# A change to a kernel

A Trainium2 kernel in raw Bass for eight cores. Each change is traced through the code before it is run; then its result is given, and at the end why.

## The inputs

From the reference program:

~~~python
kernel_name = 'mk_conv_attn_hybrid_d2_conv_nchw256_r2_8dfcd2'
~~~

The reference program's inputs, by name, type and shape, before any split over the cores:

~~~text
x: float32 [16, 128, 32, 32]
L0_conv_key_v_input_reduction: float32 [16, 128, 32, 32]
L0_conv_Wq: float32 [256, 128]
L0_conv_gq: float32 [256]
L0_conv_bq: float32 [256]
L0_conv_mq: float32 [256]
L0_conv_vq: float32 [256]
L0_conv_Wkv: float32 [32, 128]
L0_conv_gkv: float32 [32]
L0_conv_bkv: float32 [32]
L0_conv_mkv: float32 [32]
L0_conv_vkv: float32 [32]
L0_conv_Wp: float32 [128, 256]
L0_conv_gp: float32 [128]
L0_conv_bp: float32 [128]
L0_conv_mp: float32 [128]
L0_conv_vp: float32 [128]
L1_attn_ln_a_g: float32 [4, 128]
L1_attn_ln_a_b: float32 [4, 128]
L1_attn_Wq: float32 [4, 128, 256]
L1_attn_Wk: float32 [4, 128, 256]
L1_attn_Wv: float32 [4, 128, 256]
L1_attn_Wg: float32 [4, 128, 24]
L1_attn_Wo: float32 [4, 256, 128]
L1_attn_ln_f_g: float32 [2, 128]
L1_attn_ln_f_b: float32 [2, 128]
L1_attn_W1: float32 [2, 128, 256]
L1_attn_b1: float32 [2, 256]
L1_attn_W2: float32 [2, 256, 128]
L1_attn_b2: float32 [2, 128]
L1_ffn_router_w: float32 [8, 128]
L1_ffn_w1: float32 [8, 128, 128]
L1_ffn_b1: float32 [8, 128]
L1_ffn_w2: float32 [8, 128, 128]
L1_ffn_b2: float32 [8, 128]
~~~

## The kernel

This version passes the check below. Parts that the changes do not touch are left out, as marked.

~~~python
from contextlib import ExitStack
import concourse.bass as bass
import concourse.mybir as mybir
import numpy as np
F32 = mybir.dt.float32
BF16 = mybir.dt.bfloat16
F32R = mybir.dt.float32r
U32 = mybir.dt.uint32
ALU = mybir.AluOpType
ACT = mybir.ActivationFunctionType
AX = mybir.AxisListType
P = 128
CORES = 8
BATCH, C, TOK = 16, 128, 1024
IMAGES = BATCH // CORES
H, DH = 8, 32
HD = H * DH
R = 4
NBLK = TOK // R
G = NBLK // P
T = G * R
HC = P // DH
CH = H // HC
LAYERS, FFNS = 4, 2
# ... lines 25 to 40 left out
FCOLS = FB2 + C
# ... lines 42 to 52 left out
def build(nc, x, constants, tri, iota8, nsa_w, ffn_w, conv_wq, conv_wp, conv_wkv, conv_bn,
          moe_w1, moe_w2, moe_rw, moe_b1, moe_b2, x1_store, out):
    ctx = ExitStack()
    with ctx:
# ... lines 57 to 63 left out
        ps = ctx.enter_context(nc.psum_tensor("ps", [P, 8, BANK], F32))
# ... lines 65 to 92 left out
        hn_head = sb("hn_head", [P, R, C])
# ... lines 94 to 109 left out
        vc = sb("vc", [P, G * HD])
        v_sel = sb("v_sel", [P, VSLOTS, BANK])
        x1s = [v_sel[:, 2 * b:2 * b + 2, :].rearrange("p s (t c) -> p (s t) c", c=C) for b in range(IMAGES)]
        xa = sb("xa", [P, IMAGES * T, C])
        stats = sb("stats", [P, IMAGES * T, 6])
        mv = sb("mv", [P, IMAGES * T, 2])
        veps = sb("veps", [P, IMAGES * T])
        rstd = sb("rstd", [P, IMAGES * T])
        hn = sb("hn", [P, T, C])
# ... lines 119 to 126 left out
        rstd_ready = sem("rstd_ready")
        normed = sem("normed")
        head_normed = sem("head_normed")
# ... lines 130 to 132 left out
        def moments(dve, src, tiles, slots, before):
            for t, m in zip(tiles, slots):
                nc.vector.bn_stats(stats[:, m, :], src[:, t, :]).then_inc(stats_ready, 1)
            for k, m in enumerate(slots):
                dve.wait_ge(stats_ready, before + k + 1)
                nc.vector.bn_aggr(mv[:, m, :], stats[:, m, :]).then_inc(moments_ready, 1)
# ... lines 139 to 155 left out
        with nc.Block() as block:
            @block.sync
            def _(sp):
                for dst, src in ((const[:], constants[:, 0:2 * P]), (mask_in, constants[:, C_MASK:C_MASK + HC * P]),
                                 (bn[:], conv_bn), (cwq_in, conv_wq.rearrange("(a p) c -> p a c", p=P)), (cwp_in, conv_wp),
                                 (cwkv_in, conv_wkv), (tri_in, tri), (iota[:], iota8), (xin, x[0])):
                    sp.dma_start(dst, src).then_inc(weights_in, 16)
                for dst, src in ((xins[1], x[1]), (w[:], nsa_w[:, 0:2, :]), (f_all[:], ffn_w), (mrw[:], moe_rw), (mb1[:], moe_b1), (mb2[:], moe_b2)):
                    sp.dma_start(dst, src).then_inc(layer_weights_in, 16)
# ... lines 165 to 199 left out
            def _(dve):
# ... lines 201 to 222 left out
                nc.vector.tensor_scalar(cwp_in, cwp_in, bn_inv[:, 2:3], None, ALU.mult).then_inc(folded, 1)
# ... lines 224 to 323 left out
        def conv_stage(b):
            xin, x1 = xins[b], x1s[b]
            with nc.Block() as block:
# ... lines 327 to 331 left out
                def _(dve):
# ... lines 333 to 345 left out
                    nc.vector.scalar_tensor_tensor(gsum[:, 1:2], gmv[:, 0:1], gmv[:, 0:1], gmv[:, 1:2],
                                                   ALU.mult, ALU.add).then_inc(gsum_ready, 1)
# ... lines 348 to 350 left out
                    nc.vector.scalar_tensor_tensor(gvar[:], gmom[:, 1:2], LN_EPS, gvar[:], ALU.add,
                                                   ALU.subtract).then_inc(gvar_ready, 1)
                    dve.wait_ge(grstd_ready, 1)
                    for g in range(G):
                        nc.vector.tensor_scalar(
                            yin[:, g * BANK:(g + 1) * BANK].rearrange("c (r n) -> c r n", r=R),
                            xin[:, g * BANK:(g + 1) * BANK].rearrange("c (n r) -> c r n", r=R),
                            gmom[:, 0:1], grstd[:, 0:1], ALU.subtract, ALU.mult).then_inc(y_ready, 1)
                    dve.wait_ge(kv_ready, 2)
                    nc.vector.tensor_reduce(kmax[:], kv_c[0:DH, :], AX.X, ALU.max, negate=True).then_inc(kmax_ready, 1)
                    for a in range(T // 2):
# ... lines 362 to 365 left out
                        nc.vector.tensor_tensor(
# ... lines 367 to 369 left out
                            ALU.subtract).then_inc(q_less, 1)
                    for a in range(T // 2):
# ... lines 372 to 377 left out
                        if a == T // 2 - 1:
                            dve.wait_ge(q_inverse, a + 1)
                            nc.vector.tensor_tensor(rows, rows, sums.unsqueeze(2).broadcast_to([P, 2 * H, DH]),
                                                    ALU.mult).then_inc(q_soft_last, 1)
# ... lines 382 to 390 left out
                    for g in range(G):
                        dve.wait_ge(rstd_ready, g + 1)
                        for t in HALVES[g]:
                            if b == 0:
                                nc.vector.tensor_scalar(hn[:, t, :], x1[:, t, :], mv[:, t, 0:1], rstd_both[:, 1, t:t + 1],
                                                        ALU.subtract, ALU.mult).then_inc(normed, 1)
                            nc.vector.tensor_scalar(xa[:, T * b + t, :], x1[:, t, :], mv[:, t, 0:1], rstd_both[:, 0, t:t + 1],
                                                    ALU.subtract, ALU.mult).then_inc(normed, 1)
                    dve.wait_ge(normed, (2 if b == 0 else 1) * T)
                @block.gpsimd
                def _(pool):
                    pool.wait_ge(gvar_ready, 1)
                    nc.gpsimd.tensor_tensor(grstd[:], gvar[:], minus_half[:, 0:1], ALU.pow).then_inc(grstd_ready, 1)
                    for a in range(T // 2 - 1):
# ... lines 405 to 407 left out
                        nc.gpsimd.tensor_tensor(rows, rows, qsum[:, two, :].rearrange("p t h -> p (t h)").unsqueeze(2)
                                                .broadcast_to([P, 2 * H, DH]), ALU.mult).then_inc(q_soft, 1)
                    for g in range(G):
# ... lines 411 to 416 left out
                        nc.gpsimd.tensor_tensor(rstd_both[:, :, some], var_both[:, :, some],
                                                minus_half[:].rearrange("p (a t) -> p a t", a=2)[:, :, some], ALU.pow).then_inc(rstd_ready, 1)
                @block.tensor
                def _(pe):
# ... lines 421 to 426 left out
                    for t in range(T):
                        dst = ps[:, 2 + t // 2, (t % 2) * HD:(t % 2 + 1) * HD]
# ... lines 429 to 459 left out
                    for g in range(G):
                        pe.wait_ge(att_ready, CH * (g + 1))
                        for r in range(R):
                            dst = ps[:, 2 + g, r * C:(r + 1) * C]
                            lo = g * BANK + r * P
                            for a in range(CH):
                                nc.tensor.matmul(dst, big_b[:, a, lo:lo + P], cwp[:, a, :], start=(a == 0), stop=False)
                            nc.tensor.matmul(dst, ones_rows[:], cbp[:], start=False, stop=False)
                            last = nc.tensor.matmul(
                                dst, xin[:, g * BANK:(g + 1) * BANK].rearrange("c (n r) -> c r n", r=R)[:, r, :],
# ... lines 470 to 583 left out
        GROUPS = IMAGES * G
# ... lines 585 to 594 left out
        SEGS = LAYERS * IMAGES * G
        PER = R * CH
        UNITS = SEGS * PER
        TILES = SEGS * R
        KBANK, XBANK, XBANKS = 2, 4, 4
# ... lines 600 to 610 left out
        def has_ffn(seg):
            return layer_of(seg) % (LAYERS // FFNS) == LAYERS // FFNS - 1
        def ffn_of(seg):
            return layer_of(seg) // (LAYERS // FFNS)
        FFN_SEGS = [k for k in range(LAYERS * IMAGES * G) if has_ffn(k)]
        def fht_side(seg):
            return (seg + 1) % G if seg + 1 < SEGS else seg % G
        def columns(g):
            return hT[:].rearrange("c (r n) -> c r n", r=R)[:, :, g * P:(g + 1) * P]
# ... lines 620 to 628 stand in the diff
        for k in range(SEGS):
            nxt = PER * (k + 1)
            last = k == SEGS - 1
            places = [(UNITS, LAST_TAIL + n) for n in range(len(TAIL))] if last else [(nxt + n, place) for n, place in TAIL]
            at(places[0], ("ot", k, 0), ("ot", k, 1))
            at(places[1], ("wo", k, 0))
            if has_ffn(k):
# ... lines 636 to 638 left out
                at(places[5], ("ff2", k, 0))
        at((BEFORE, 0), ("ht", 0, 0), ("qt", 0, 0), ("kc", 0, 0))
        at((BEFORE, 1), ("qt", 0, 1))
        at((BEFORE, 2), ("qk", 0, R - 1), ("vg", 0, R - 1), *[("qk", 0, r) for r in range(R - 1)])
        at((BEFORE, 3), *[("vg", 0, r) for r in range(R - 1)], ("vc", 0, 0))
        for k in range(1, SEGS):
            for (n, place), job in HEAD:
# ... lines 646 to 648 left out
        for s in range(UNITS + 1):
            now, parts = s < UNITS, range(unit(s)[1] + 1)
# ... lines 651 to 654 left out
        for n in range(len(TAIL)):
            X_ORDER = X_ORDER + jobs_at(UNITS, LAST_TAIL + n)
        X_USE = {key: n for n, key in enumerate(X_ORDER)}
# ... lines 658 to 660 left out
        X_AFTER = [used_before(n, bank) for n, bank in enumerate(X_BANK)]
        LAST_KV = [max([(name, k, r) for name in ("qk", "vg") for r in range(R)], key=X_USE.get) for k in range(SEGS)]
        def x_bank(key):
            return ps[:, X_BANK[X_USE[key]], :]
        DVE_KEYS = ("wo", "ff2")
        ACT_USE = {key: n for n, key in enumerate([key for key in X_ORDER if key[0] not in DVE_KEYS])}
        def evacuated(eng, key):
            if key[0] in DVE_KEYS:
                eng.wait_ge(xa_ready, UPDATES.index(key) + 1)
            else:
                eng.wait_ge(act_out, ACT_USE[key] + 1)
        def read_out(eng, key):
            evacuated(eng, key)
# ... lines 674 to 684 left out
        CHUNKS_BEFORE = [sum(unit(v)[1] + 1 for v in range(u)) for u in range(UNITS + 1)]
# ... lines 686 to 693 left out
        WEIGHTED = [sum(weight_steps(m) for m in range(n)) for n in range(TILES + 1)]
        def terms_count(tile):
            return R + tile % R + 2 + (tile % R == 0)
        TERMED = [sum(2 + (m % R == 0) for m in range(n)) for n in range(TILES + 1)]
        gathers = ps[:, KBANK:KBANK + 2, :].rearrange("p b (h j k d) -> p (b h) j k d", h=2, j=R, k=2)
        OWN_ORDER = (0, 1, BEFORE, 2, 3)
        OWN_JOBS = []
        for k in range(SEGS):
            g = k % G
            slot = 0
            for r in OWN_ORDER:
                t, n = R * g + max(r, 0), max(r, 0) + 1
                q = q_tok[:, t, :].rearrange("p (h d) -> p h d", h=H).unsqueeze(1).broadcast_to([P, n, H, DH])
                if r == BEFORE:
                    keys, dst = kv_prev[:, g, 0, :].rearrange("p (h d) -> p h d", h=H).unsqueeze(1), lw[:, t, :, 0].unsqueeze(1)
                else:
                    keys, dst = kv[:, g, 0:n, 0, :].rearrange("p j (h d) -> p j h d", h=H), lg[:, t, :, 0:n].rearrange("p h j -> p j h")
                OWN_JOBS.append((r, n, slot, q, keys, dst))
# ... lines 712 to 715 left out
        NORMS = [("head", k) for k in range(G, GROUPS)]
        for k in range(SEGS):
            if has_ffn(k):
                NORMS.append(("ffn", k))
            if k + GROUPS < SEGS:
                NORMS.append(("head", k + GROUPS))
        FFN_NORMS = [k for what, k in NORMS if what == "ffn"]
        HEAD_NORMS = list(range(G, SEGS))
        UPDATES = [key for key in X_ORDER if key[0] in ("wo", "ff2")]
        UPDATES_PER_TAIL = 2
        def slots_of(seg):
            first = R * (seg % GROUPS)
            return range(first, first + R)
        FINISH = [("channels", 0), ("up", 0, 0), ("up", 0, 1), ("logits", 0), ("gelu", 0, 0), ("gelu", 0, 1),
                  ("down", 0, 0), ("up", 0, 2), ("tail", 0), ("route", 0), ("tail", 1), ("share", 0), ("down", 0, 1), ("gelu", 0, 2),
                  ("norm_ffn",), ("bias", 0), ("up", 0, 3), ("tail", 2), ("add", 0, 0), ("tail", 3), ("tail", 4), ("gelu", 0, 3),
                  ("down", 0, 2), ("up", 0, 4), ("add", 0, 1), ("leaky",), ("down", 0, 3), ("up", 0, 5), ("gelu", 0, 4),
                  ("add", 0, 2), ("rows", 1), ("add", 0, 3), ("tail", 5), ("gelu", 0, 5), ("norm", 1), ("down", 0, 4), ("up", 0, 6),
# ... lines 734 to 736 left out
        for m in range(1, GROUPS):
            more = m + 1 < GROUPS
            meanwhile = {0: [("bias", m)], 1: [("out", m - 1)]}
            if more:
                meanwhile[0] = meanwhile[0] + [("rows", m + 1)]
                meanwhile.update({2: [("norm", m + 1)], 3: [("channels", m + 1)], 4: [("logits", m + 1)], 5: [("route", m + 1)],
                                6: [("share", m + 1)]})
            for e in range(EXPERTS):
                FINISH += [("down", m, e)] + meanwhile.get(e, []) + [("add", m, e)]
                coming = (m, e + 2) if e + 2 < EXPERTS else (m + 1, e + 2 - EXPERTS)
                if coming[0] < GROUPS:
                    FINISH += [("up", *coming), ("gelu", *coming)]
        FINISH.append(("out", GROUPS - 1))
# ... lines 750 to 752 left out
        CHANNEL_BANKS = (1,) + (ROWS_BANK,) * (GROUPS - 1)
        OUT_BANK = XBANK + 2
        def last_tail(n):
            return jobs_at(UNITS, LAST_TAIL + n)
        def hidden(seg):
            first = R * (seg % GROUPS)
            return xa[:, first:first + R, :].rearrange("p t c -> p (t c)")
        def by_gpsimd(u):
            return u // CH < TILES - 1
        def values_times_weights(engine, u):
            seg, g, r, a, t = unit(u)
            return engine.tensor_tensor(
                terms[:, u // CH % 2, a * P:(a + 1) * P, 0:R].rearrange("p (h d) j -> p h j d", h=HC),
                v_sel[:, u % VSLOTS, :].rearrange("p (h j d) -> p h j d", h=HC, j=R),
                pt[:, t, a * HC:(a + 1) * HC, R:2 * R].unsqueeze(3).broadcast_to([P, HC, R, DH]), ALU.mult)
# ... lines 768 to 774 left out
        def kv_half(seg, part, a):
            return kv_part[:, seg % G, part, a * HC:(a + 1) * HC, :].rearrange("p h (x d) -> p h x d", d=DH)
        def low_part(eng, engine, seg, a, ready):
            eng.wait_ge(high_ready, CH * seg + a + 1)
            engine.tensor_tensor(kv_half(seg, 1, a), kv_whole(seg, a), kv_half(seg, 0, a).bitcast(F32),
                                 ALU.subtract).then_inc(ready, 1)
        def layers():
            with nc.Block() as block:
                @block.sync
                def _(sp):
                    def next_weights(i):
                        filled(sp, ("wo", GROUPS * i + GROUPS - 1, 0))
                        sp.dma_start(w[:, i % 2], nsa_w[:, (i + 2) % LAYERS, :]).then_inc(w_loaded, 16)
                        sp.wait_ge(w_loaded, 16 * (i + 1))
                    for k in range(SEGS):
                        g = k % G
                        evacuated(sp, max([("qk", k, R - 1), ("vg", k, R - 1)], key=X_USE.get))
# ... lines 792 to 795 left out
                        if k % GROUPS == 1 and 1 <= k // GROUPS < LAYERS - 1:
                            next_weights(k // GROUPS - 1)
                    sp.wait_ge(own_ready, OWN_STEPS * SEGS)
# ... lines 799 to 801 left out
                    for b in range(IMAGES):
                        sp.wait_ge(kdot_ready, UNITS - PER * (IMAGES - 1 - b))
# ... lines 804 to 958 left out
                def _(pe):
# ... lines 960 to 964 left out
                    def project(key):
# ... lines 966 to 968 left out
                        if name in ("ht", "fht"):
                            if name == "fht":
                                pe.wait_ge(normed, R * (FFN_NORMS.index(seg) + 1))
                            elif seg >= G:
                                pe.wait_ge(head_normed, R * (HEAD_NORMS.index(seg) + 1))
# ... lines 974 to 1012 left out
                        elif name == "ff2":
                            pe.wait_ge(leaky_ready, CH * (FFN_SEGS.index(seg) + 1))
# ... lines 1015 to 1023 left out
                    def score_matmuls(u):
# ... lines 1025 to 1031 left out
                        for c in range(g + 1):
                            dst = score_banks(u)[:, c, :]
                            last = nc.tensor.matmul(dst.rearrange("p (h n) -> p h n", h=HC), qT[:, a, t * P:(t + 1) * P],
                                                    k_blocks[:, a, :, c * P:(c + 1) * P], start=True, stop=c < g)
                        last = nc.tensor.matmul(dst, identb[:], maskb[:], start=False, stop=True)
                        last.then_inc(s_ready, 1)
                    def gather(u):
                        seg, g, r, a, t = unit(u)
                        evacuated(pe, ("hot", u, g))
                        if gathered_whole(u):
                            evacuated(pe, LAST_KV[seg])
# ... lines 1043 to 1049 left out
                        for h in range(HC):
                            dst = ps[:, KBANK + h // 2, (h % 2) * 2 * P:(h % 2 + 1) * 2 * P]
                            for c in range(g + 1):
                                one = chunks(hot, u)[:, c, h * P:(h + 1) * P]
                                if c == g and gathered_whole(u):
                                    last = nc.tensor.matmul(dst, one.bitcast(F32),
# ... lines 1056 to 1058 left out
                                for part in range(PARTS):
                                    last = nc.tensor.matmul(dst, one, kv_part[:, c, part, a * HC + h, :],
                                                            start=(c == 0 and part == 0), stop=(c == g and part == PARTS - 1))
# ... lines 1062 to 1067 left out
                    for s in range(UNITS + 1):
                        seg, g, r, a, t = unit(s)
                        now = s < UNITS
                        ahead = s + 1 < UNITS
                        project_all(s, 0)
                        if s % CH == 0 and s:
                            dst = free(("pvt", s // CH - 1, 0))
                            evacuated(pe, ("pv", s - 1, 0))
                            for half in range(CH):
                                last = nc.tensor.transpose(dst[:, half * P:(half + 1) * P], pv_t[:, half, :], ident)
                            last.then_inc(x_full, 1)
                        if now:
                            for c in range(g + 1):
                                dst = free(("e", s, c))
                                pe.wait_ge(exp_ready, HC * (s + 1))
                                for h in range(HC):
                                    last = nc.tensor.transpose(dst[:, h * P:(h + 1) * P],
                                                               e_tok[:, s % 2, h, c * P:(c + 1) * P], ident)
                                last.then_inc(x_full, 1)
                            if ahead:
                                score_matmuls(s + 1)
                        project_all(s, 1)
                        if now:
                            if s % PER == 0:
                                evacuated(pe, ("vc", seg, 0))
                            evacuated(pe, ("e", s, g))
                            dst = free(("pv", s, 0))
                            for c in range(g + 1):
                                for h in range(HC):
                                    lo = c * HD + (a * HC + h) * DH
                                    last = nc.tensor.matmul(dst[h * DH:(h + 1) * DH, 0:P], vc[:, lo:lo + DH],
# ... lines 1099 to 1103 left out
                        if now:
                            for c in range(g + 1):
                                dst = free(("hot", s, c))
                                pe.wait_ge(hot0_ready, CHUNKS_BEFORE[s] + c + 1)
                                for before in range(c):
                                    nc.tensor.matmul(dst, none_before, hot0[:, before, :], start=before == 0, stop=False)
                                nc.tensor.matmul(dst, first_only, hot0[:, c, :], start=c == 0, stop=True).then_inc(x_full, 1)
                        project_all(s, 3)
                    for step, *of in FINISH:
                        m = of[0] if of else 0
                        g = m % G
                        if step == "tail":
                            project_all(UNITS, LAST_TAIL + of[0])
                        elif step == "channels":
                            pe.wait_ge(row_normed, R * (m + 1))
                            if m == 0:
                                pe.wait_ge(exp_ready, HC * UNITS)
# ... lines 1121 to 1125 left out
                        elif step == "logits":
# ... lines 1127 to 1129 left out
                            else:
                                pe.wait_ge(kdot_ready, UNITS)
                                pe.wait_ge(v_out, UNITS)
# ... lines 1133 to 1136 left out
                        elif step == "share":
# ... lines 1138 to 1141 left out
                        elif step == "bias":
# ... lines 1143 to 1149 left out
                        elif step == "up":
# ... lines 1151 to 1159 left out
                        elif step == "down":
# ... lines 1161 to 1173 left out
                        elif step == "out":
# ... lines 1175 to 1183 left out
                def _(pool):
                    def own_products(seg, jobs):
                        for k in [OWN_STEPS * seg + job for job in jobs]:
                            r, n, slot, q, keys, dst = OWN_JOBS[k]
# ... lines 1188 to 1193 left out
                            else:
                                evacuated(pool, ("qk", seg, r))
                            nc.gpsimd.tensor_tensor(own_prod[:, slot:slot + n].rearrange("p j (h d) -> p j h d", h=H), q, keys,
                                                    ALU.mult).then_inc(own_mul, 1)
                    def norm(what, seg):
                        n = NORMS.index((what, seg))
                        tiles = slots_of(seg)
                        some = slice(tiles[0], tiles[-1] + 1)
                        pool.wait_ge(moments_ready, R * (n + 1))
# ... lines 1203 to 1208 stand in the diff
                        nc.gpsimd.tensor_tensor(rows, rows, f_all[:, ffn_of(seg), FB2:FB2 + C].unsqueeze(1).broadcast_to([P, R, C]),
                                                ALU.add).then_inc(offset_ready, 1)
                    def blocks_term(tile, n):
                        evacuated(pool, ("pvt", tile, 0))
                        nc.gpsimd.tensor_tensor(
                            terms[:, tile % 2, :, n].rearrange("p (h d) -> p h d", h=H),
                            pv_out[:, tile % PVSLOTS, :].rearrange("p (h d) -> p h d", h=H),
                            scaled(tile).unsqueeze(2).broadcast_to([P, H, DH]), ALU.mult).then_inc(term_ready, 1)
                    def own_terms(tile, n):
                        seg, r = divmod(tile, R)
                        g = seg % G
                        nc.gpsimd.tensor_tensor(
# ... lines 1221 to 1223 left out
                            ALU.mult).then_inc(term_ready, 1)
# ... lines 1225 to 1227 left out
                    def open_gates(seg):
                        g = seg % G
                        evacuated(pool, LAST_KV[seg])
                        some = gates[:, R * g:R * (g + 1)].rearrange("p t a h -> p (t a h)")
                        nc.gpsimd.tensor_scalar(some, some, 1.0, None, ALU.add).then_inc(gates_ready, 1)
                        pool.wait_ge(gates_ready, seg + 1)
                    def selection_less(tile):
                        seg, r = divmod(tile, R)
                        t = R * (seg % G) + r
                        pool.wait_ge(smax_ready, tile + 1)
                        if tile >= 2:
                            pool.wait_ge(sel_sum, tile - 1)
                        nc.gpsimd.tensor_tensor(ls[:, tile % 2], lg[:, t], smax[:].unsqueeze(2).broadcast_to([P, H, 2 * R]),
                                                ALU.subtract).then_inc(ls_ready, 1)
                    def window_less(seg, half):
                        g = seg % G
                        for r in (2 * half, 2 * half + 1):
                            t = R * g + r
                            pool.wait_ge(win_max, R * seg + r + 1)
                            src = lg[:, t, :, r - 1:r + 1] if r else lw[:, t]
                            last = nc.gpsimd.tensor_tensor(lw[:, t], src, wmax[:, t].unsqueeze(2).broadcast_to([P, H, 2]), ALU.subtract)
                        last.then_inc(win_less, 1)
                    def own_arguments(seg):
                        g = seg % G
                        pool.wait_ge(mean_step, 3 * (seg + 1))
                        if seg:
                            pool.wait_ge(own_exp_ready, seg)
                        nc.gpsimd.tensor_tensor(own_arg[:, g], neg_best[:].unsqueeze(1).broadcast_to([P, 2, H]), neg_last[:, g],
                                                ALU.subtract).then_inc(own_arg_ready, 1)
                    def own_block_total(seg):
# ... lines 1258 to 1261 left out
                        chained(total_step, 2 * seg + 1, nc.gpsimd.tensor_tensor(total, total, own_exp[:, g, 1], ALU.mult))
                        chained(total_step, 2 * seg + 2, nc.gpsimd.tensor_tensor(total, total, own_exp[:, g, 0], ALU.add))
                    def gate(tile):
# ... lines 1265 to 1271 left out
                        nc.gpsimd.tensor_tensor(sums[:, t], sums[:, t], gates[:, t], ALU.mult).then_inc(gated, 1)
# ... lines 1273 to 1276 left out
                    def weights(tile):
# ... lines 1278 to 1280 left out
                        step = WEIGHTED[tile]
                        pool.wait_ge(inverse_ready, tile + 1)
                        nc.gpsimd.tensor_tensor(pt[:, t], ex[:, tile % 2], inverse[:, t, 1].unsqueeze(2).broadcast_to([P, H, 2 * R]),
                                                ALU.mult).then_inc(weight_step, 1)
                        nc.gpsimd.tensor_tensor(pw[:, t], lw[:, t], inverse[:, t, 2].unsqueeze(2).broadcast_to([P, H, 2]),
                                                ALU.mult).then_inc(weight_step, 1)
                        step += 2
                        if r == R - 1:
                            nc.gpsimd.tensor_tensor(cw[:, tile % CWSLOTS, :], inverse[:, t, 0], own_exp[:, g, 1], ALU.mult).then_inc(weight_step, 1)
                            nc.gpsimd.tensor_tensor(own_w[:], inverse[:, t, 0], own_exp[:, g, 0], ALU.mult).then_inc(weight_step, 1)
                            step += 2
                            pool.wait_ge(weight_step, step)
                            chained(weight_step, step + 1, nc.gpsimd.tensor_scalar(own_w[:], own_w[:], 1.0 / R, None, ALU.mult))
                            chained(weight_step, step + 2, nc.gpsimd.tensor_tensor(
                                pt[:, t, :, 0:R], pt[:, t, :, 0:R], own_w[:].unsqueeze(2).broadcast_to([P, H, R]), ALU.add))
                        else:
                            if g == 0:
                                nc.gpsimd.tensor_scalar(cw[:, tile % CWSLOTS, :], inverse[:, t, 0], not_first[:, 0:1], None,
                                                        ALU.mult).then_inc(weight_step, 1)
                                step += 1
                            pool.wait_ge(weight_step, step)
                        if r:
                            last = nc.gpsimd.tensor_tensor(pt[:, t, :, r - 1:r + 1], pt[:, t, :, r - 1:r + 1], pw[:, t], ALU.add)
# ... lines 1304 to 1310 stand in the diff
                        buf = terms[:, tile % 2]
                        n = R
                        if tile >= 2:
                            pool.wait_ge(o_ready, tile - 1)
                        if by_gpsimd(CH * tile):
# ... lines 1316 to 1330 stand in the diff
                            nc.gpsimd.tensor_tensor(
                                buf[:, :, n].rearrange("p (h d) -> p h d", h=H),
                                kv_prev[:, g, 1, :].rearrange("p (h d) -> p h d", h=H),
                                pw[:, t, :, 0].unsqueeze(2).broadcast_to([P, H, DH]), ALU.mult).then_inc(term_ready, 1)
                            n += 1
                        blocks_term(tile, n)
                    def row_norm(m):
                        pool.wait_ge(row_moments, R * (m + 1))
                        nc.gpsimd.tensor_scalar(veps[:, group(m)], mv[:, group(m), 1], LN_EPS, None, ALU.add).then_inc(row_veps, 1)
                        pool.wait_ge(row_veps, m + 1)
                        nc.gpsimd.tensor_tensor(rstd[:, group(m)], veps[:, group(m)], minus_half[:, group(m)], ALU.pow).then_inc(row_rstd, 1)
                    pool.wait_ge(layer_weights_in, 16 * LATE_LOADS)
                    own_products(0, range(3))
                    open_gates(0)
                    window_less(0, 0)
                    selection_less(0)
                    for tile in range(TILES):
                        seg, r = divmod(tile, R)
                        ahead = seg + 1 < SEGS
                        if r < 2:
                            own_products(seg, [3 + r])
                        if r == R - 1:
                            if ahead:
                                own_products(seg + 1, range(3))
                            own_block_total(seg)
                        gate(tile)
# ... lines 1357 to 1377 stand in the diff
                        nc.gpsimd.tensor_tensor(gap[:, some], euler[:, some], gap[:, some], ALU.pow).then_inc(gap_exp, 1)
                    for step, *of in FINISH:
                        if step == "route":
# ... lines 1381 to 1386 stand in the diff
                @block.vector
                def _(dve):
                    steps = 0
                    def link(ins):
                        nonlocal steps
                        steps += 1
                        ins.then_inc(chain, 1)
                        dve.wait_ge(chain, steps)
                    def block_mean(seg):
                        evacuated(dve, ("ht", seg, 0))
# ... lines 1397 to 1400 left out
                    def largest(u):
                        if u < UNITS:
                            dve.wait_ge(s_ready, u + 1)
                            nc.vector.tensor_reduce(max_of(u), scores(u), AX.XY, ALU.max, negate=True).then_inc(negmax_ready, 1)
                    def candidates(u, c):
# ... lines 1406 to 1409 left out
                        evacuated(dve, ("e", u, c))
                        nc.vector.tensor_scalar(hot0[:, c, :], x_bank(("e", u, c)), e_top[:, 0:1], None,
                                                ALU.is_ge).then_inc(hot0_ready, 1)
                    def selected_products(u):
# ... lines 1414 to 1416 left out
                        nc.vector.tensor_tensor(prod[:, u % 2], gathers[:, :, :, 0, :],
                                                q.unsqueeze(2).broadcast_to([P, HC, R, DH]), ALU.mult).then_inc(kdot_ready, 1)
# ... lines 1419 to 1431 left out
                    def selection_max(tile):
# ... lines 1433 to 1435 left out
                        dve.wait_ge(own_ready, OWN_STEPS * seg + OWN_ORDER.index(r) + 1)
# ... lines 1437 to 1442 left out
                    def selected_values(u):
                        dve.wait_ge(weight_step, WEIGHTED[TILES])
                        dve.wait_ge(v_out, u + 1)
                        values_times_weights(nc.vector, u).then_inc(vdot_ready, 1)
                    def reciprocals(tile):
                        t = local(tile)[3]
                        dve.wait_ge(gated, tile + 1)
                        nc.vector.reciprocal(inverse[:, t], sums[:, t]).then_inc(inverse_ready, 1)
                    def add_terms(tile):
                        seg, g, r, t = local(tile)
                        dve.wait_ge(term_ready, TERMED[tile + 1])
                        if by_gpsimd(CH * tile):
                            dve.wait_ge(vdot_pool, CH * (tile + 1))
                        else:
                            dve.wait_ge(vdot_ready, CH)
                        if r == 0 and seg:
                            filled(dve, ("ot", seg - 1, CH - 1))
                        nc.vector.tensor_reduce(o_tok[:, r, :], terms[:, tile % 2, :, 0:terms_count(tile)],
                                                AX.X, ALU.add).then_inc(o_ready, 1)
                    def own_scores(seg, jobs):
                        for k in [OWN_STEPS * seg + job for job in jobs]:
                            _, n, slot, _, _, dst = OWN_JOBS[k]
                            dve.wait_ge(own_mul, k + 1)
                            nc.vector.tensor_reduce(dst, own_prod[:, slot:slot + n].rearrange("p j (h d) -> p j h d", h=H),
                                                    AX.X, ALU.add).then_inc(own_ready, 1)
                    def own_block_score(seg):
# ... lines 1469 to 1472 left out
                        nc.vector.tensor_scalar(neg_last[:, g, 0], neg_last[:, g, 0], -1.0 / R, None, ALU.mult).then_inc(mean_step, 1)
# ... lines 1474 to 1497 left out
                    def add_to_residual(key):
                        seg = key[1]
                        filled(dve, key)
                        if key[0] == "ff2":
                            dve.wait_ge(offset_ready, FFN_SEGS.index(seg) + 1)
                        nc.vector.tensor_tensor(hidden(seg), x_bank(key), hidden(seg), ALU.add).then_inc(xa_ready, 1)
                        norm = ("head", seg + GROUPS) if key[0] == "ff2" or not has_ffn(seg) else ("ffn", seg)
# ... lines 1505 to 1519 stand in the diff
                            nc.vector.scalar_tensor_tensor(z_buf[:, a, :], z_buf[:, a, :], 0.01, z_buf[:, a, :],
                                                           ALU.mult, ALU.max).then_inc(leaky_ready, 1)
                    def expert_rows(m):
                        some = group(m)
                        dve.wait_ge(x1_back, 16 * (m // G + 1))
                        dve.wait_ge(xa_ready, UPDATES.index(("ff2", SEGS - GROUPS + m, 0)) + 1)
                        link(nc.vector.tensor_tensor(x2[:, some], x2[:, some], xa[:, some], ALU.add))
                        for t in slots_of(m):
                            nc.vector.bn_stats(stats[:, t, :], x2[:, t, :]).then_inc(row_stats, 1)
                        for t in slots_of(m):
                            dve.wait_ge(row_stats, t + 1)
                            nc.vector.bn_aggr(mv[:, t, :], stats[:, t, :]).then_inc(row_moments, 1)
                    def expert_norm(m):
# ... lines 1533 to 1535 left out
                        for r, t in enumerate(slots_of(m)):
                            nc.vector.tensor_scalar(hn2[:, R * (m % G) + r, :], x2[:, t, :], mv[:, t, 0:1], rstd[:, t:t + 1],
                                                    ALU.subtract, ALU.mult).then_inc(row_normed, 1)
                        dve.wait_ge(row_normed, R * (m + 1))
                        link(nc.vector.tensor_tensor(x2[:, group(m)], x2[:, group(m)], hn2[:, group(m % G)], ALU.add))
                    def route(m):
# ... lines 1542 to 1550 left out
                        nc.vector.tensor_tensor(gap[:, some], rmax[:, some, 1], rmax[:, some, 0], ALU.subtract).then_inc(gap_ready, 1)
# ... lines 1552 to 1556 left out
                        for k, pick in enumerate((pick0, pick1)):
# ... lines 1558 to 1563 left out
                        link(nc.vector.tensor_tensor(share1[:, some], gap[:, some], share0[:, some], ALU.mult))
                        for part, pick in ((share0, pick0), (share1, pick1)):
                            ins = nc.vector.tensor_tensor(pick[:, some], pick[:, some],
                                                          part[:, some].unsqueeze(2).broadcast_to([P, R, EXPERTS]), ALU.mult)
# ... lines 1568 to 1572 left out
                    own_scores(0, range(3))
                    window_max(0, 0)
                    for k in range(G, GROUPS):
                        moments(dve, xa, slots_of(k), slots_of(k), R * NORMS.index(("head", k)))
                    for s in range(UNITS + 4):
                        now = s < UNITS
                        seg, q = s // PER, s % PER
# ... lines 1580 to 1599 stand in the diff
                            if q == 2 and seg:
                                own_scores(seg, range(3))
                                window_max(seg, 0)
                            if q == 4:
                                own_scores(seg, [3])
                            if q == 6:
                                own_scores(seg, [4])
# ... lines 1607 to 1623 stand in the diff
                                window_sum(tile // R, tile % R // 2)
                            selection_sum(tile)
# ... lines 1626 to 1631 stand in the diff
                            selection_max(tile)
                        if s == UNITS - 1:
                            expert_rows(0)
                        if s == UNITS:
                            evacuated(dve, ("e", UNITS - 2, G - 1))
                            expert_norm(0)
                    for step, *of in FINISH:
                        m = of[0] if of else 0
                        if step == "tail":
# ... lines 1641 to 1648 stand in the diff
                            expert_rows(m)
                        elif step == "norm":
                            expert_norm(m)
                        elif step == "route":
                            route(m)
                        elif step == "bias":
                            dve.wait_ge(b2_ps, m + 1)
                            rows = x2[:, group(m)].rearrange("p t c -> p (t c)")
                            nc.vector.tensor_tensor(rows, ps[:, LOGITS_BANK, :], rows, ALU.add).then_inc(acc_ready, 1)
                        elif step == "add":
# ... lines 1659 to 1662 left out
                            for r in range(R):
# ... lines 1664 to 1666 left out
                                nc.vector.scalar_tensor_tensor(x2[:, at, :], ps[:, DOWN_BANK + k % 2, r * C:(r + 1) * C], share[:, t, e:e + 1],
                                                               x2[:, at, :], ALU.mult, ALU.add).then_inc(down_used, 1)
# ... lines 1669 to 1688 left out
def kernel(**inputs):
# ... lines 1690 to 1702 left out
    ffn = np.zeros((P, FFNS, FCOLS), np.float32)
    ffn[:, :, F1:F1 + FF] = L("W1").transpose(1, 0, 2)
    ffn[:, :, F2:F2 + CH * C] = L("W2").reshape(FFNS, CH, P, C).transpose(2, 0, 1, 3).reshape(P, FFNS, CH * C)
    ffn[:, :, FB1:FB1 + CH] = L("b1").reshape(FFNS, CH, P).transpose(2, 0, 1)
    ffn[:, :, FB2:FB2 + C] = L("b2")
    ffn[:, :, FLNG], ffn[:, :, FLNB] = L("ln_f_g").T, L("ln_f_b").T
# ... lines 1709 to 1715 left out
    shared = {
        "constants": const, "tri": tri, "iota8": iota8,
        "nsa_w": nsa, "ffn_w": ffn,
# ... lines 1719 to 1733 left out
~~~

## The check

Each version is built for the chip and then run in the instruction-level simulator with its race detector on. The run must end, and the outputs must be finite and agree with the reference within bounds. A version can fail by a data race, a semaphore race, a deadlock, NaN or inf, wrong values, a read of memory that it has not written, or a refusal by the build. The simulator fills memory that was never written with NaN and refuses most reads of bytes that still belong to an earlier tile. The race detector takes semaphore waits and drains, with what follows from them, as order. Queue order serves between TensorE's matmuls and transposes, except in the row-tile case below; on another engine it does not order a compute instruction's write after an earlier compute instruction's read, whatever the distance. It also counts as data races, when nothing orders them, two engines on one PSUM bank and 32-partition quadrant, reads included; two matmuls from different row tiles of one tiling mode into one bank and quadrant; and two Pool instructions in which different Q7 cores both read or both write the same 16 partitions, the cores being counted from each operand's start partition. A wait on an engine's compute instruction covers its earlier compute instructions. Most reads of SBUF or PSUM bytes last written under another tensor's name are refused, padding included.

## Change 1, to the kernel above

~~~diff
--- before.py
+++ after.py
@@ -620,9 +620,9 @@
         JOBS = {}
         def at(place, *jobs):
             JOBS.setdefault(place, []).extend(jobs)
-        TAIL = ((4, 0), (4, 2), (6, 0), (6, 2), (6, 3), (7, 2))
-        HEAD = (((-3, 3), "ht"), ((-2, 0), "qt 0"), ((-2, 1), "qt 1"), ((-2, 3), "kc"), ((-2, 3), "qk 0"),
-                ((-1, 0), "qk 3"), ((-1, 2), "vg 3"), ((-1, 3), "qk 1"), ((-1, 3), "vg 0"), ((0, 0), "vc"), ((0, 0), "qk 2"),
+        TAIL = ((4, 0), (4, 2), (6, 1), (6, 3), (7, 1), (7, 3))
+        HEAD = (((-4, 3), "ht"), ((-3, 1), "qt 0"), ((-3, 2), "qt 1"), ((-2, 2), "kc"), ((-2, 2), "qk 0"),
+                ((-2, 3), "qk 3"), ((-1, 1), "vg 3"), ((-1, 2), "vc"), ((-1, 2), "qk 1"), ((-1, 3), "vg 0"), ((0, 1), "qk 2"),
                 ((0, 2), "vg 1"), ((0, 3), "vg 2"))
         def jobs_at(u, place):
             return JOBS.get((u, place), [])
@@ -1203,6 +1203,16 @@
                         nc.gpsimd.tensor_scalar(veps[:, some], mv[:, some, 1], LN_EPS, None, ALU.add).then_inc(veps_ready, 1)
                         pool.wait_ge(veps_ready, n + 1)
                         nc.gpsimd.tensor_tensor(rstd[:, some], veps[:, some], minus_half[:, some], ALU.pow).then_inc(rstd_ready, 1)
+                    def normalise(what, seg, dst, ready):
+                        pool.wait_ge(rstd_ready, NORMS.index((what, seg)) + 1)
+                        for r, m in enumerate(slots_of(seg)):
+                            nc.gpsimd.tensor_scalar(dst[:, r, :], xa[:, m, :], mv[:, m, 0:1], rstd[:, m:m + 1],
+                                                    ALU.subtract, ALU.mult).then_inc(ready, 1)
+                    def ffn_norm(seg):
+                        normalise("ffn", seg, hn[:, R * (seg % G):R * (seg % G + 1)], normed)
+                    def head_norm(seg):
+                        evacuated(pool, ("ht", seg - 1, 0))
+                        normalise("head", seg, hn_head, head_normed)
                     def ffn_offset(seg):
                         rows = xa[:, slots_of(seg)[0]:slots_of(seg)[-1] + 1, :]
                         pool.wait_ge(normed, R * (FFN_NORMS.index(seg) + 1))
@@ -1304,7 +1314,7 @@
                         else:
                             last = nc.gpsimd.tensor_tensor(pt[:, t, :, 0], pt[:, t, :, 0], pw[:, t, :, 1], ALU.add)
                         chained(weight_step, WEIGHTED[tile + 1], last)
-                    def terms_of(tile, meanwhile=()):
+                    def terms_of(tile):
                         seg, r = divmod(tile, R)
                         g = seg % G
                         t = R * g + r
@@ -1316,15 +1326,6 @@
                             for u in (CH * tile, CH * tile + 1):
                                 pool.wait_ge(v_out, u + 1)
                                 values_times_weights(nc.gpsimd, u).then_inc(vdot_pool, 1)
-                        if r == 1:
-                            window_less(seg, 1)
-                            own_arguments(seg)
-                        if tile + 1 < TILES:
-                            selection_less(tile + 1)
-                        if r == R - 1 and seg + 1 < SEGS:
-                            window_less(seg + 1, 0)
-                        for part in meanwhile:
-                            part()
                         own_terms(tile, n)
                         n += r + 1
                         if r == 0:
@@ -1357,21 +1358,30 @@
                         weights(tile)
                         if tile == TILES - 2:
                             row_norm(0)
-                        meanwhile = []
+                        terms_of(tile)
+                        if r == 1:
+                            window_less(seg, 1)
+                            own_arguments(seg)
+                        if r == R - 1 and ahead:
+                            open_gates(seg + 1)
+                            window_less(seg + 1, 0)
+                        if tile + 1 < TILES:
+                            selection_less(tile + 1)
                         if tile == 0:
-                            meanwhile = [lambda: [norm("head", k) for k in range(G, GROUPS)]]
+                            for k in range(G, GROUPS):
+                                norm("head", k)
                         if r == 0 and seg:
                             if has_ffn(seg - 1):
-                                meanwhile = [lambda: norm("ffn", seg - 1)]
+                                norm("ffn", seg - 1)
+                                ffn_norm(seg - 1)
+                                ffn_offset(seg - 1)
                             elif seg - 1 + GROUPS < SEGS:
-                                meanwhile = [lambda: norm("head", seg - 1 + GROUPS)]
-                        if r == 2 and seg and has_ffn(seg - 1) and seg - 1 + GROUPS < SEGS:
-                            meanwhile = [lambda: norm("head", seg - 1 + GROUPS)]
-                        terms_of(tile, meanwhile)
-                        if r == R - 1 and ahead:
-                            open_gates(seg + 1)
-                        if r == 0 and seg and has_ffn(seg - 1):
-                            ffn_offset(seg - 1)
+                                norm("head", seg - 1 + GROUPS)
+                        if r == R - 1:
+                            if seg and has_ffn(seg - 1) and seg - 1 + GROUPS < SEGS:
+                                norm("head", seg - 1 + GROUPS)
+                            if seg + G < SEGS:
+                                head_norm(seg + G)
                     def gap_exponential(m):
                         some = group(m % G)
                         pool.wait_ge(gap_ready, m + 1)
@@ -1381,6 +1391,7 @@
                             gap_exponential(of[0])
                         elif step == "norm_ffn":
                             norm("ffn", SEGS - 1)
+                            ffn_norm(SEGS - 1)
                             ffn_offset(SEGS - 1)
                         elif step == "rows":
                             row_norm(of[0])
@@ -1505,15 +1516,6 @@
                         if norm in NORMS:
                             dve.wait_ge(xa_ready, UPDATES.index(key) + 1)
                             moments(dve, xa, slots_of(seg), slots_of(seg), R * NORMS.index(norm))
-                    def normalise(what, seg, dst, ready):
-                        dve.wait_ge(rstd_ready, NORMS.index((what, seg)) + 1)
-                        for r, m in enumerate(slots_of(seg)):
-                            nc.vector.tensor_scalar(dst[:, r, :], xa[:, m, :], mv[:, m, 0:1], rstd[:, m:m + 1],
-                                                    ALU.subtract, ALU.mult).then_inc(ready, 1)
-                    def ffn_norm(seg):
-                        normalise("ffn", seg, hn[:, R * (seg % G):R * (seg % G + 1)], normed)
-                    def head_norm(seg):
-                        normalise("head", seg, hn_head, head_normed)
                     def leaky(seg):
                         for a in range(CH):
                             evacuated(dve, ("ff1", seg, a))
@@ -1580,20 +1582,21 @@
                         tail = seg - 1 if now and seg >= 1 else None
                         ahead = seg + 1 if now and seg + 1 < SEGS else None
                         ffn = tail is not None and has_ffn(tail)
+                        if q == 0 and G <= seg <= SEGS and has_ffn(seg - 2) and s <= UNITS:
+                            add_to_residual(("ff2", seg - 2, 0))
                         if now:
                             candidates(s, 0)
                             candidates(s, 1)
                         largest(s + 1)
-                        if s % CH == 0 and 4 <= s <= UNITS + 2:
-                            reciprocals((s - 4) // CH)
-                        if q == 6 and ahead is not None:
+                        if s == UNITS + 2:
+                            selected_values(UNITS - 2)
+                            selected_values(UNITS - 1)
+                        if s % CH and s >= 5:
+                            add_terms((s - 5) // CH)
+                        if q == 5 and ahead is not None:
                             block_mean(ahead)
-                        if q == 1 and ahead is not None and ahead >= G:
-                            head_norm(ahead)
                         if q == 7 and ffn:
                             leaky(tail)
-                        if s % CH and s >= 5 and q == R - 1:
-                            add_terms((s - 5) // CH)
                         if now:
                             if q in (2, 3):
                                 low_part(dve, nc.vector, seg, q - 2, low_ready)
@@ -1607,17 +1610,8 @@
                                 own_block_score(seg)
                                 window_max(seg, 1)
                         if tail is not None:
-                            if q == 5 and ffn:
-                                ffn_norm(tail)
                             if q == 4:
                                 add_to_residual(("wo", tail, 0))
-                            if ffn and q == 7:
-                                add_to_residual(("ff2", tail, 0))
-                        if s == UNITS + 2:
-                            selected_values(UNITS - 2)
-                            selected_values(UNITS - 1)
-                        if s % CH and s >= 5 and q != R - 1:
-                            add_terms((s - 5) // CH)
                         if s % CH and 3 <= s <= UNITS + 1:
                             tile = (s - 3) // CH
                             if tile % CH == 0:
@@ -1626,6 +1620,8 @@
                         if 1 <= s <= UNITS:
                             selected_products(s - 1)
                             selected_scores(s - 1)
+                        if s % CH and 3 <= s <= UNITS + 1:
+                            reciprocals((s - 3) // CH)
                         if s % CH == 0 and 2 <= s <= UNITS:
                             tile = (s - 2) // CH
                             hide_first(tile)
@@ -1641,8 +1637,6 @@
                             for key in last_tail(of[0]):
                                 if key in UPDATES:
                                     add_to_residual(key)
-                        elif step == "norm_ffn":
-                            ffn_norm(SEGS - 1)
                         elif step == "leaky":
                             leaky(SEGS - 1)
                         elif step == "rows":
~~~

### Trace

1. Hunks in order.
 - TAIL and HEAD: PE issue places of ff jobs, ht, qt, kc, qk, vg, vc (X banks, act_out order).
 - `normalise`, `ffn_norm`, `head_norm` added on Pool: write hn, hn_head; read xa, mv, rstd; increment normed, head_normed.
 - `terms_of`: loses `meanwhile`, window_less, own_arguments and selection_less.
 - Pool tile loop: those calls now follow `terms_of`, with norms and head_norm.
 - Pool FINISH: ffn_norm(SEGS - 1) added.
 - DVE: normalise family removed.
 - DVE loop: ff2 add moves to q == 0 two segments on; add_terms, selected_values, reciprocals and block_mean move.
 - DVE FINISH: norm_ffn removed.

2. Sizes: H=8, R=4, G=2, CH=2, GROUPS=4, SEGS=16, PER=8, UNITS=128, TILES=64. FFN segments are 4-7 and 12-15.

3. Is normalise legal on Pool? It is a `tensor_scalar` with SBUF operands and two `[P,1]` scalars, mv and rstd, both starting at partition 0. Pool already runs `tensor_scalar` with `not_first[:, 0:1]`. No PSUM is touched, and the Trainium skill's GPSIMD page bars Pool from PSUM. Legal.

4. Are its inputs ordered? `norm` on Pool waits `moments_ready` at R*(n+1), which covers the DVE xa write and bn_aggr. normalise then waits `rstd_ready`, Pool's own pow. That page warns that consecutive Pool instructions are no barrier between cores; here the wait stands anyway. Closed.

5. Does the NORMS order still match? The list is head 2, 3, then 4..7, ffn 4, head 8, ffn 5, head 9, and so on. Pool does heads 2 and 3 at tile 0; seg 1 r=0 gives head 4; seg 5 r=0 gives ffn 4, r=3 gives head 8; seg 6 gives ffn 5, head 9; seg 8 gives ffn 7, head 11; seg 9 gives head 12. DVE does wo of seg-1 at 8seg+4 and its ff2 at 8(seg+1), before the next wo at 8(seg+1)+4. UPDATES has the same order, as ff2 sits at (7,3) and the next wo at (4,2). The three orders agree.

6. Can hn_head be overwritten while PE reads it? `head_norm` does `evacuated(pool, ("ht", seg - 1, 0))`, so the transpose of the previous segment has completed. For hn, ffn_norm(seg) follows the wo moments of seg, which lie after PE's older fht on the same side, and after ht 0/1 the first time. Both closed.

7. Can mv, rstd or xa be overwritten under Pool's new reads? For ffn: ffn_offset waits normed, DVE's ff2 add waits offset_ready, and the next moments follow it. For head k: the next write is after wo k, which depends on ht k and so on head_normed. rstd is rewritten only after such moments. Closed by those chains, not by Pool queue order.

8. Deadlock at r=0, seg=5 (tile 20)? DVE at s=43 does add_terms(19), selection_sum(20), reciprocals(20). Pool then weights and terms_of(20), and selection_less(21) needs smax from s=44. norm("ffn",4) needs wo 4 at s=44, whose PE job is at (44,2) after ot at (44,0), which needs o_ready of tile 19 from s=43. DVE at 45 waits gate(21), which Pool reaches after that. fht is at (46,1), later than all of these. No cycle.

9. Deadlock at r=3, tile 23? reciprocals(23) run at s=49. Then open_gates(6) needs vg 2 at (48,3), window_less(6,0) needs window_max at s=50, selection_less(24) needs s=50, norm("head",8) needs the ff2 4 add at s=48, and head_norm(7) needs ht 6 from s=44. PE wants head_normed for 7 at (52,3). DVE at 50 asks own_products(6, range(3)), issued by Pool before gate(23). reciprocals(24) come at s=51. Nothing runs backward.

10. r=1, tile 21: window_less(5,1) and own_arguments need s=46. DVE reaches 46 after add_terms(20) and reciprocals(21) at 45, both supplied beforehand; own_scores [4] uses products issued at the start of tile 21. Closes.

11. Could leaky at q == 7 hang, with ff1 now at (7,1)? At s=47 DVE first does candidates, largest(48) and add_terms(21). score_matmuls(48) precede place 1 on PE, and terms for tile 21 rest on s=45. PE reaches (47,1), leaky runs, ff2 at (47,3) follows, and DVE adds it at s=48. It ends.

12. vc moves to (-1,2). Its evacuation for even k overwrites chunk 0, which seg k-1 (g=1) still reads in its `pv` matmuls. The last are in s=8k-1, printed after `project_all(s, 1)` and before the place-3 call. The place-2 call is in the left-out lines 1099-1103, which follow the pv matmul. So the evacuation, which needs PE's vc job full, covers the pv reads. The consumer waits `evacuated(pe, ("vc", seg, 0))`. Closed.

13. kc at (-2,2) overwrites k_blocks. score_matmuls(8k-1) are issued in s=8k-2 before place 1, so the last old read precedes it. qk 0 for seg k at (8k-2,2) refills kv side g: PE there has passed hot(8k-3), so DVE finished s=8k-4 and add_terms(4k-5) at 8k-5; own_terms of seg k-2 is done. Safe.

14. ht at (8k-4,3) refills hT side g. The older fht on that side has its last ff1 at 8(k-2)+7 = 8k-9. block_mean at q=5 is 8k-3, after ht and before kc. The bank choice and ACT order are left out but derive from X_ORDER.

15. The end. ff2 14 sits at PE (127,3); DVE adds it at s=128 with seg=16, admitted by `seg <= SEGS` and `s <= UNITS`. expert_rows(0) at 127 needs ff2 12, added at 112. row_norm(0) needs only that; it stands before terms_of(62), needed at s=129. reciprocals(63) at 129 precede selected_values at 130 and add_terms(63) at 131. expert_norm(0) waits e(126,1), while fht 14 is now at (126,1), after those transposes. Would hn2 sharing hn matter? leaky(14) at s=127 has already waited ff1, covering that fht. Closed.

16. FINISH: ffn 15 is normed on Pool after wo 15's moments, and tail(2) comes afterwards. normed has one incrementing engine within the layers. No other loss is visible.

17. The riskiest access is Pool's write to hn_head, closed by `evacuated(pool, ("ht", seg - 1, 0))`, followed by vc's early refill, closed by PE order. No fault was met; left-out ACT lines leave some doubt. The forecast is a pass.

Verdict before the run: it passes the check (chance of passing: 80 in 100).

### Result

The version passed the check. It also gave the right result on a Trainium2 chip.

## Why change 1 passed

A near version deadlocked:

~~~text
DeadlockException: Deadlock detected!
simulate(): machine quiescent with 8 timeline(s) still parked — deadlock:
  Core 0: PE waits for DVE, DVE waits for ACT, ACT waits for PE.
  Core 0: PE is stuck at I-7248 (EventSemaphore, just before kernel.py:1084): xa_ready (Sem182) is 7 and must be >= 8. DVE I-15296 (TensorTensor, kernel.py:1514) would add 1, but comes 3 instructions after I-15291, where DVE is stuck; 16 more instructions would add to it.
  Core 0: DVE is stuck at I-15291 (TensorScalarPtr, kernel.py:1422): act_out (Sem145) is 364 and must be >= 365. ACT I-2313 (Activation, kernel.py:816) would add 1, but ACT is stuck at it; 475 more instructions would add to it.
[cut]
~~~

From that version to this one:

~~~diff
--- before.py
+++ after.py
@@ -1583,4 +1583,6 @@
                         ahead = seg + 1 if now and seg + 1 < SEGS else None
                         ffn = tail is not None and has_ffn(tail)
+                        if q == 0 and G <= seg <= SEGS and has_ffn(seg - 2) and s <= UNITS:
+                            add_to_residual(("ff2", seg - 2, 0))
                         if now:
                             candidates(s, 0)
@@ -1590,6 +1592,4 @@
                             selected_values(UNITS - 2)
                             selected_values(UNITS - 1)
-                        if q == 0 and G <= seg <= SEGS and has_ffn(seg - 2) and s <= UNITS:
-                            add_to_residual(("ff2", seg - 2, 0))
                         if s % CH and s >= 5:
                             add_terms((s - 5) // CH)
~~~

The easiest break was a cycle over one X bank. The new `TAIL` puts the ff2 job at place (7, 3), the last `project_all` of a unit, so PE's next `free(("e", s, c))` may need the bank ff2 filled. Through `evacuated`, a bank held by a `DVE_KEYS` job is released only by `xa_ready`, that is by DVE's `add_to_residual`.

This version issues `add_to_residual(("ff2", seg - 2, 0))` before `candidates(s, 0)`. From other engines it waits only for the filled bank and `offset_ready`, both obtainable before the e transposes.

The near version had the same lines after `candidates` and `largest`. Its message fits: `xa_ready` is 7 and must be 8. UPDATES runs wo 0 to wo 4, ff2 4, wo 5, ff2 5, so the eighth is ff2 5, due at s = 56. PE is stuck just before the e transpose. DVE is stuck at the TensorScalarPtr of `candidates`. `act_out` must be 365, and counted in PE's printed order the 365th job that ACT evacuates is e(56, 1) (the same count over the whole run gives 840, the message's 364 + 1 + 475). So it is `candidates(56, 1)`, with `largest` and then the add with its waits behind it. ACT waits for PE to fill e(56, 1), and PE is stuck before exactly that transpose. Segment 6 has g = 0, so no e(48, 1) follows ff2 4; the bank choice lines are left out, so the reuse of the bank itself is shown only by PE's wait. The rule, in-order engines waiting in a cycle, comes from the code and the message.

The trace in hindsight. The forecast was right, but the deciding order was not examined. Step 11 came nearest: "ff2 at (47,3) follows, and DVE adds it at s=48. It ends." It never asked whether the add precedes `candidates(48, 0)`, nor whether PE's `free` for the next e needs ff2's bank; the near version differs only there and hangs. Steps 8 to 10 tested other waits, and step 17 named `hn_head` as the riskiest access instead. The recounted steps show no false statement. Steps 12 and 14 rest partly on left-out lines (place 2, bank choice); step 15's question on hn2 rests on an unprinted definition. The pass settles those doubts for the simulator, and the separate chip run gave the right result.

To carry over. When a job that fills a rotating PSUM bank moves to the end of a step and its evacuation to the next step, check that the evacuating engine issues it before any wait on a later fill that may reuse that bank.
